# Transformer block with causal linear attention and group-routed mixture of experts

A Trainium2 kernel in raw Bass, and a series of changes to it. Each change is traced through the code, then its result is given.

The kernel runs 16 batches of 512 tokens through layer norm, causal linear attention in four 128-token chunks, a second layer norm and a routed mixture of experts. Each engine walks its own list from `program(engine)`, which joins a prologue, a repeated step with fixed batch lags and an epilogue. All weights but the router's arrive in pieces through `staging` and are split into high and low parts, so that products with them are sums of three matmuls. PSUM banks are handed over by counts: `filled` rises as the Tensor engine writes, and `drained` rises per bank as a reader empties it. Semaphores with values from tables such as `FILLED` and `USES` order all engines and DMAs.

## The inputs

The reference program's inputs, by name, type and shape:

~~~text
L0_attn_x: float32 [16, 512, 256]
L0_attn_Wq: float32 [256, 256]
L0_attn_Wk: float32 [256, 256]
L0_attn_Wv: float32 [256, 256]
L0_attn_Wo: float32 [256, 256]
L0_ffn_gate_w: float32 [8, 256]
L0_ffn_correction_bias: float32 [8]
L0_ffn_Wg: float32 [8, 256, 128]
L0_ffn_Wu: float32 [8, 256, 128]
L0_ffn_Wd: float32 [8, 128, 256]
L0_ffn_Wg_s: float32 [256, 128]
L0_ffn_Wu_s: float32 [256, 128]
L0_ffn_Wd_s: float32 [128, 256]
~~~

## The kernel

This version passes the check below. Parts that the changes do not touch are left out, as marked.

~~~python
import concourse.bass as bass
from concourse import mybir
from contextlib import ExitStack
import numpy as np
B, S, D = 16, 512, 256
H, DH = 16, 16
E, FF = 8, 128
GROUPS, TOP_GROUPS, TOP_K = 4, 2, 4
ROUTE_SCALE = 2.5
LN_EPS, ATT_EPS, ROUTE_EPS = 1e-5, 1e-8, 1e-20
P = 128
SUBS = S // P
RG = P // SUBS
KC = D // P
MH = P // DH
PAIRS = H // 2
PER_G = E // GROUPS
SLOTS = E + 1
HALF = SUBS // 2
ET, HR, CW, SM, XB = 3, 3, 4, 8, 3
BANKS = 6
WARM = 16
BEGIN, END = 3, B
STEP = {
    "PE": """
        up.5.3 wo.1.2 wo.0.2 down.0.3 down.1.3 scores.1.1 gate.6.3 down.2.3 gate.8.3 up.8.3 gate.7.3 up.7.3
# ... lines 27 to 55 left out
FIRST = {
# ... lines 57 to 82 left out
    "DVE": """
# ... lines 84 to 87 left out
        ln2_apply.0.0 mask.6.1 mask.8.1 mask.10.1 turn.3.0 turn.2.0 state.1.1 cum.1.1 mask.14.1 mask.12.1
        den.0.1 den.1.1 gate.1.0 spread.0.1 turn.0.2 router.0.0 mult.0.1 gate.2.0 gate.0.0 turn.1.2 route.0.0
        rank0.0.0 up.0.0 spread.1.1 rank1.0.0 q.0.2 k.0.2 q_split.0.2 mult.1.1 cum.0.2 up.1.0 k.1.2 cum.1.2 q.1.2 mask.2.2
        mask.3.2 up.2.0 mask.0.2 mask.1.2 den.0.2 gate.4.0 gate.3.0 den.1.2 state.0.2 gate.5.0 up.5.0 up.3.0
        up.4.0
        """,
    "SP": """
        load_x.0.0 consts.0.0 piece.0.0 piece.1.0 piece.2.0 load_x.0.1 piece.3.0 piece.4.0 piece.5.0 piece.6.0
        piece.7.0 load_x.0.2 piece.8.0 piece.9.0 cw_store.0.0 cw_load.3.0 cw_load.0.0 cw_load.2.0 cw_load.1.0
        cw_load.5.0 cw_load.4.0 cw_load.7.0 cw_load.6.0
        """,
}
LAST = {
    "PE": """
# ... lines 102 to 145 left out
BANK = {
# ... lines 147 to 155 left out
BANKED = ("turn", "v", "k", "q", "k_turn", "state", "scores", "o", "wo", "router", "gate", "up")
def entries(text):
    return [(name, int(i), int(n)) for name, i, n in (entry.split(".") for entry in text.split())]
def program(engine):
    step = entries(STEP[engine])
    middle = [(name, i, t - lag) for t in range(BEGIN, END) for name, i, lag in step if 0 <= t - lag < B]
    return entries(FIRST[engine]) + middle + entries(LAST[engine])
def slot_weights(i, b):
    return (i + 1) % SLOTS if b == B - 1 else i
def fills(name, i):
    if name == "scores":
        return [("scores", 4 * i + g) for g in range(4)]
    if name == "values":
        return [("o", i // 2)] if i % 2 == 0 else []
    return [(name, i)] if name in BANKED else []
def nth(engine, names, per=1):
    count, table = 0, {}
    for name, i, b in program(engine):
        if name in names:
            count += per
            table[name, i, b] = count
    return table
def nth_of(engine, name, i, per=1):
    batches = [b for other, j, b in program(engine) if (other, j) == (name, i)]
    return {b: per * (n + 1) for n, b in enumerate(batches)}
def fill_counts():
    count, table = 0, {}
    for name, i, b in program("PE"):
        if name == "scores":
            for g in range(4):
                count += 1
                table["scores", 4 * i + g, b] = count
        elif name in BANKED or name in ("values", "inter"):
            count += 1
            table[name, i, b] = count
    return table
def bank_uses():
    count, table = [0] * BANKS, {}
    for name, i, b in program("PE"):
        for use in fills(name, i):
            count[BANK[use]] += 1
            table[use + (b,)] = count[BANK[use]]
    return table
FILLED, USES = fill_counts(), bank_uses()
TURNED = [{b for name, j, b in program("PE") if (name, j) == part} for part in (("turn", 0), ("turn", 2), ("k_turn", 0))]
def linear_attention_moe(nc, x, w_qkvo, w_gate_up, w_down, w_router, bias, consts, out):
    f32, f32r = mybir.dt.float32, mybir.dt.float32r
    ALU, ACT, AX = mybir.AluOpType, mybir.ActivationFunctionType, mybir.AxisListType
    ctx = ExitStack()
    with ctx:
        def sb(name, shape, dt=f32):
            return ctx.enter_context(nc.sbuf_tensor(name, shape, dt))
        def ps(name, shape):
            return ctx.enter_context(nc.psum_tensor(name, shape, f32))
        def sem(name):
            return ctx.enter_context(nc.semaphore(name))
# ... lines 212 to 251 left out
        def compared(n):
            return compare[:, 0:SUBS * n, 0:2 * n].rearrange("p (s a) (t b) -> p s a t b", s=SUBS, t=2)
# ... lines 254 to 264 left out
        et = sb("et", [P, ET, S])
        h_hi, h_lo = (sb(f"h_{n}", [P, HR, S], f32r) for n in ("hi", "lo"))
        bank = [ps(f"bank{i}", [P, S]) for i in range(BANKS)]
        y_bank = [ps(f"y_bank{i}", [P, 2, D]) for i in range(2)]
        cw_dram = nc.dram_tensor("cw_dram", [2, E, S], f32, kind="Internal").ap()
        x_dram = [nc.dram_tensor(f"x{i}_dram", [2, SUBS * D, P], f32, kind="Internal").ap() for i in (1, 2)]
        k_dram = nc.dram_tensor("k_dram", [2, KC * (SUBS - 1) * P, P], f32, kind="Internal").ap()
        x_v = x.rearrange("b (s p) d -> b p s d", p=P)
        out_v = out.rearrange("b (s p) d -> b p s d", p=P)
        small_in, zeros_set = sem("small_in"), sem("zeros_set")
        split_hi, SPLIT_HI = sem("split_hi"), nth("ACT", ("piece",))
        attn_split, SPLIT_DVE = sem("attn_split"), nth("DVE", ("piece",))
        split_lo, SPLIT_POOL = sem("split_lo"), nth("POOL", ("piece",))
        x_half = sem("x_half")
        x_loaded = [sem(f"x_loaded{i}") for i in range(XB)]
        out_sent = [sem(f"out_sent{i}") for i in range(2)]
        cw_stored = sem("cw_stored")
        cw_loaded = [sem(f"cw_loaded{i}") for i in range(CW)]
        cw_last = [sem(f"cw_last{i}") for i in range(E - CW)]
        filled = sem("filled")
        drained = [sem(f"drained{i}") for i in range(BANKS)]
        down_done, half_done = sem("down_done"), sem("half_done")
        DOWN = nth("PE", ("down",))
# ... lines 288 to 298 left out
        EXPO = nth("ACT", ("k", "q"))
# ... lines 300 to 303 left out
        UNSPLIT = min(b for _, _, b in K_HI)
# ... lines 305 to 326 left out
        GOT = [nth_of("SP", "get", i, 16) for i in range(3)]
# ... lines 328 to 330 left out
        def wait_for(eng, s, value):
            if value > shown.get((id(eng), id(s)), 0):
                eng.wait_ge(s, value)
                shown[id(eng), id(s)] = value
        def wait(eng, s, table, name, i, b):
            if b >= 0:
                wait_for(eng, s, table[name, i, b])
        def wait_filled(eng, name, i, b):
            wait(eng, filled, FILLED, name, i, b)
        def wait_drained(eng, name, i, b):
            if b >= 0:
                wait_for(eng, drained[BANK[name, i]], USES[name, i, b])
        def wait_free(eng, use, b):
            n = USES[use + (b,)] - 1
            if n > 0:
                wait_for(eng, drained[BANK[use]], n)
        def wait_blocks(eng, i, b):
            n = BLOCKED["blocks", i, b] - 1
            if n > 0:
                wait_for(eng, put_done, 64 * n)
            else:
                for j in range(4):
                    wait_filled(eng, "scores", j, UNSPLIT - 1)
        def wait_weighed(eng, i, b):
            if ("weigh", i, b) in WEIGHED:
                wait_for(eng, weighed, WEIGHED["weigh", i, b])
            else:
                wait_for(eng, weighed_dve, WEIGHED_DVE["weigh", i, b])
        def wait_h_lo(eng, i, b):
            if ("split", i, b) in H_LO:
                wait_for(eng, h_lo_done, H_LO["split", i, b])
            else:
                wait_for(eng, h_lo_dve, H_LO_DVE["split", i, b])
        def cw_extra(k):
            return scores[:, k - CW, :, :].rearrange("p a q -> p (a q)")
        def cw_buffer(eng, i, b):
            k = slot_weights(i, b) - 1
            if b == B - 1 and k >= CW:
                wait_for(eng, cw_last[k - CW], 16)
                return cw_extra(k)
            n = E * b + k
            wait_for(eng, cw_loaded[n % CW], 16 * (n // CW + 1))
            return cw_all[:, n % CW, :]
        def wait_at(eng, i, b):
            if b < 0:
                return
            if ("at", i, b) in AT_LO:
                wait_for(eng, at_lo_done, AT_LO["at", i, b])
            else:
                wait_for(eng, at_lo_pool, AT_POOL["at", i, b])
        def wait_normal(eng, which, b):
            for i in (2 * which, 2 * which + 1):
                if b in TURNED[which]:
                    wait_drained(eng, "turn", i, b)
                else:
                    wait_for(eng, taken_lo, TAKEN_LO["take", i, b])
        def slot(b, e, n):
            return divmod(SLOTS * b + e - n, SLOTS)
        GU = 2 * KC * FF
# ... lines 390 to 392 left out
        PIECES = [(w_qkvo[:, kc], 4 * D, wa_hi[:, kc], wa_lo[:, kc]) for kc in range(KC)]
# ... lines 394 to 403 left out
        NP, NS = len(PIECES), len(staging)
        staged = [sem(f"staged{n}") for n in range(NP)]
        GATE_PIECE = [KC + i // 2 for i in range(SLOTS)]
        DOWN_PIECE = [KC + (SLOTS + 1) // 2 + i // 4 for i in range(SLOTS)]
        def wait_split(eng, n):
            if ("piece", n, 0) in SPLIT_DVE:
                wait_for(eng, attn_split, SPLIT_DVE["piece", n, 0])
            else:
                wait_for(eng, split_lo, SPLIT_POOL["piece", n, 0])
        block = ctx.enter_context(nc.Block())
        @block.sync
        def _(sp):
            def load_x(b):
                wait_drained(sp, "wo", 0, b - XB)
                wait_drained(sp, "wo", 1, b - XB)
                if b == 0:
                    sp.dma_start(x_in[0][:, 0:HALF, :], x_v[0][:, 0:HALF, :]).then_inc(x_half, 16)
                    sp.dma_start(x_in[0][:, HALF:SUBS, :], x_v[0][:, HALF:SUBS, :]).then_inc(x_loaded[0], 16)
                else:
                    sp.dma_start(x_in[b % XB][:, :, :], x_v[b]).then_inc(x_loaded[b % XB], 16)
            for name, i, b in program("SP"):
                if name == "load_x":
                    load_x(b)
                elif name == "consts":
                    sp.dma_start(cst[:, :], consts).then_inc(small_in, 16)
                    sp.dma_start(bias_sb[:, :], bias.partition_broadcast(P)).then_inc(small_in, 16)
                    sp.dma_start(wr[:, :, :], w_router).then_inc(small_in, 16)
                elif name == "piece":
                    if i >= NS:
                        wait_split(sp, i - NS)
                    src, cols, _, _ = PIECES[i]
                    sp.dma_start(staging[i % NS][:, 0:cols], src).then_inc(staged[i], 16)
                elif name == "cw_store":
                    sp.wait_ge(cw_turned, b + 1)
                    for g in range(SUBS):
                        sp.dma_start(cw_dram[b % 2][:, g * P:(g + 1) * P], cw_t[RG * g:RG * g + E, :])\
                            .then_inc(cw_stored, 16)
                elif name == "cw_load":
                    sp.wait_ge(cw_stored, 64 * b + 64)
                    if b == 0:
                        for n in range(NS, NP):
                            wait_split(sp, n)
                    if b == B - 1 and i >= CW:
                        for j in range(SUBS):
                            wait_filled(sp, "values", j, b)
                        dst, landed_sem = cw_extra(i), cw_last[i - CW]
                    else:
                        if E * b + i >= CW:
                            before, j = divmod(E * b + i - CW, E)
                            wait_weighed(sp, j + 1, before)
                        dst, landed_sem = cw_all[:, i % CW, :], cw_loaded[i % CW]
                    sp.dma_start(dst, cw_dram[b % 2, i].partition_broadcast(P)).then_inc(landed_sem, 16)
                elif name == "put":
                    sp.wait_ge(blocked, BLOCKED["blocks", i, b])
                    n = 2 * KC * (SUBS - 1) * P // 64 if i == 2 else SUBS * D // 32
                    for g in range(4):
# ... lines 460 to 463 left out
                elif name == "get":
                    sp.wait_ge(put_done, PUT["put", i, b])
                    if i == 2:
                        wait_filled(sp, "state", 0, b - 1)
                        wait_filled(sp, "state", 1, b - 1)
                        sp.dma_start(k_tok[:, :, :, :].rearrange("p m c d -> p (m c) d"),
                                     k_dram[b % 2].rearrange("(n p) d -> p n d", p=P)).then_inc(got[2], 16)
                    else:
                        sp.dma_start(landed[i].rearrange("p s k n -> p (s k) n"),
                                     x_dram[i][b % 2].rearrange("(n p) d -> p n d", p=P)).then_inc(got[i], 16)
                elif name == "store":
                    for j in range(2):
                        half = slice(j * HALF, (j + 1) * HALF)
                        sp.wait_ge(y_drained, Y_DRAINED["result", 0, b] - 1 + j)
                        sp.dma_start(out_v[b][:, half, :], x_mid[b % 2][:, half, :]).then_inc(out_sent[b % 2], 16)
            sp.wait_ge(out_sent[0], 32 * (B // 2))
            sp.wait_ge(out_sent[1], 32 * (B // 2))
        @block.scalar
        def _(act):
            def weights_high(n):
                _, cols, hi, _ = PIECES[n]
                act.wait_ge(staged[n], 16)
                nc.scalar.activation(hi, staging[n % NS][:, 0:cols], ACT.Copy).then_inc(split_hi, 1)
            act.wait_ge(zeros_set, 1)
            nc.scalar.activation(warm[:, :], power, ACT.Tanh)
            for name, i, b in program("ACT"):
# ... lines 490 to 525 left out
                elif name == "v":
                    if b == 0:
                        act.wait_ge(zeros_set, 2)
                    act.wait_ge(filled, FILLED["v", i, b])
                    for j in range(4):
# ... lines 531 to 537 left out
                elif name in ("k", "q"):
                    e = int(name == "q")
                    act.wait_ge(filled, FILLED[name, i, b])
                    wait_drained(act, name, 1 - i, b if i == 1 else b - 1)
                    nc.scalar.activation(expo[:, e, :], bank[BANK[name, i]][:, :], ACT.Relu, scale=-1.0)\
                        .then_inc(relu_done, 1)
                    act.wait_ge(relu_done, EXPO[name, i, b])
                    nc.scalar.activation(expo[:, e, :], expo[:, e, :], ACT.Exp, scale=-1.0)\
                        .then_inc(exp_done, 1)
                elif name == "q_split":
                    act.wait_ge(drained[BANK["q", i]], USES["q", i, b])
                    if b == 0:
                        act.wait_ge(small_in, 48)
                    wait_filled(act, "scores", 11 - 8 * i, b if i == 1 else b - 1)
                    wait_filled(act, "scores", 15 - 8 * i, b if i == 1 else b - 1)
                    dst = q_hi[:, :, :] if ("k_split", i, b) in K_HI else q_half
                    for j in range(2):
                        nc.scalar.activation(dst[:, j, :], qf[:, i, :], ACT.Copy,
                                             scale=cst[:, C_EO + j:C_EO + j + 1]).then_inc(q_half_done, 1)
                elif name == "k_split":
                    act.wait_ge(drained[BANK["k", i]], USES["k", i, b])
# ... lines 559 to 567 left out
                elif name == "mask":
                    if b == 0:
                        wait_split(act, KC + (i % SM) // 2)
                    act.wait_ge(filled, FILLED["scores", i, b])
                    wait_filled(act, "values", (i // 4 - 2) % 4, b if i >= 8 else b - 1)
# ... lines 573 to 597 left out
                elif name == "split":
# ... lines 599 to 603 left out
                    wait(act, down_done, DOWN, "down", e, before)
                    nc.scalar.activation(h_hi[:, i % HR, :], et[:, i % ET, :], ACT.Copy).then_inc(h_hi_done, 1)
        @block.gpsimd
        def _(pool):
            nc.gpsimd.memset(power, -0.5).then_inc(zeros_set, 1)
            nc.gpsimd.memset(v_win[:, :, :, 1, :], 0.0).then_inc(zeros_set, 1)
            nc.gpsimd.memset(cw[:, :, :], 0.0).then_inc(zeros_set, 1)
            pool.wait_ge(zeros_set, 1)
            for name, i, b in program("POOL"):
                if name == "piece":
                    pool.wait_ge(split_hi, SPLIT_HI["piece", i, 0])
                    _, cols, hi, lo = PIECES[i]
                    nc.gpsimd.tensor_tensor(lo, staging[i % NS][:, 0:cols], hi.bitcast(f32), ALU.subtract)\
                        .then_inc(split_lo, 1)
                elif name == "rstd1":
                    pool.wait_ge(var1_ready, VAR1["ln1_stats", 0, b])
                    wait(pool, norm1_ready, NORM1, "ln1_apply", 0, b - 1)
                    nc.gpsimd.tensor_tensor(rstd1[:, :], veps1[:, :], power, ALU.pow).then_inc(rstd1_ready, 1)
                    pool.wait_ge(rstd1_ready, b + 1)
                    nc.gpsimd.tensor_tensor(shift1[:, :], minus_mean[:, :], rstd1[:, :], ALU.mult)\
                        .then_inc(shift_ready, 1)
                elif name == "take":
                    pool.wait_ge(taken_hi, TAKEN_HI["take", i, b])
                    dst, hi = (xa_lo, xa_hi) if i < 2 else (xt_lo[b % 2], xt_hi[b % 2])
                    nc.gpsimd.tensor_tensor(dst[:, i % 2, :].rearrange("p (s n) -> p s n", n=P),
                                            landed[i // 2][:, :, i % 2, :],
                                            hi[:, i % 2, :].bitcast(f32).rearrange("p (s n) -> p s n", n=P),
                                            ALU.subtract).then_inc(taken_lo, 1)
                elif name == "k_split":
                    pool.wait_ge(k_hi_done, K_HI["k_split", i, b])
                    nc.gpsimd.tensor_tensor(k_lo[:, i, :], kf[:, i, :], k_hi[:, i, :].bitcast(f32), ALU.subtract)\
                        .then_inc(k_lo_done, 1)
                elif name == "rstd2":
                    pool.wait_ge(var2_ready, VAR2["ln2_stats", 0, b])
                    wait(pool, norm2_ready, NORM2, "ln2_apply", 0, b - 1)
                    nc.gpsimd.tensor_tensor(rstd2[:, :], veps2[:, :], power, ALU.pow).then_inc(rstd2_ready, 1)
                elif name == "qk":
                    pool.wait_ge(cum_done, CUM["cum", i, b])
                    pool.wait_ge(drained[BANK["q", i]], USES["q", i, b])
                    nc.gpsimd.tensor_tensor(cum[:, i, :], cum[:, i, :], qf[:, i, :], ALU.mult).then_inc(qk_done, 1)
                elif name == "mask":
                    pool.wait_ge(drained[BANK["scores", i]], USES["scores", i, b])
                    nc.gpsimd.tensor_tensor(scores[:, i % SM, :, :], scores[:, i % SM, :, :],
                                            causal.unsqueeze(1).broadcast_to([P, 4, P]), ALU.mult).then_inc(masked, 1)
                elif name == "at":
                    pool.wait_ge(at_hi_done, AT_HI["at", i, b])
                    nc.gpsimd.tensor_tensor(at_lo[:, i, :], num_t[:, i, :], at_hi[:, i, :].bitcast(f32), ALU.subtract)\
                        .then_inc(at_lo_pool, 1)
                elif name == "weigh":
                    weights = cw_buffer(pool, i, b)
                    pool.wait_ge(drained[BANK["up", i]], USES["up", i, b])
                    nc.gpsimd.tensor_tensor(et[:, i % ET, :], et[:, i % ET, :], weights, ALU.mult).then_inc(weighed, 1)
                elif name == "split":
                    pool.wait_ge(h_hi_done, H_HI["split", i, b])
                    nc.gpsimd.tensor_tensor(h_lo[:, i % HR, :], et[:, i % ET, :], h_hi[:, i % HR, :].bitcast(f32),
                                            ALU.subtract).then_inc(h_lo_done, 1)
        @block.vector
        def _(dve):
            pair = sig_c[:, :, :].rearrange("p s (g t) -> p s g t", t=PER_G)
            own = [0]
            def link(ins):
                own[0] += 1
                ins.then_inc(chain, 1)
                dve.wait_ge(chain, own[0])
            def layernorm_stats(src, mv, veps, ready, loaded=None, value=0):
                for s in range(SUBS):
                    if loaded is not None and s == HALF:
                        dve.wait_ge(loaded, value)
                    last = nc.vector.bn_stats(stats[:, s, :], src[:, s, :])
                link(last)
                for j in range(SUBS):
                    last = nc.vector.bn_aggr(mv[:, j, :], stats[:, j, :])
                link(last)
                nc.vector.tensor_scalar(veps[:, :], mv[:, :, 1], LN_EPS, None, ALU.add).then_inc(ready, 1)
            def beaten(values, n, cmp, before, rank):
                other = values.unsqueeze(2).broadcast_to([P, SUBS, n, n])
                own_v = values.unsqueeze(3).broadcast_to([P, SUBS, n, n])
                nc.vector.tensor_tensor(cmp[:, :, :, 0, :], other, own_v, ALU.is_gt)
                link(nc.vector.tensor_tensor(cmp[:, :, :, 1, :], other, own_v, ALU.is_equal))
                link(nc.vector.tensor_tensor(cmp[:, :, :, 1, :], cmp[:, :, :, 1, :],
                                             before.unsqueeze(1).broadcast_to([P, SUBS, n, n]), ALU.mult))
                link(nc.vector.tensor_reduce(rank[:, :, :], cmp[:, :, :, :, :].rearrange("p s a t b -> p (s a) (t b)"),
                                             AX.X, ALU.add))
            link(nc.vector.memset(compare[:, :, DH:DH + 1], ATT_EPS))
            for name, i, b in program("DVE"):
                if name == "piece":
                    _, cols, hi, lo = PIECES[i]
                    dve.wait_ge(split_hi, SPLIT_HI["piece", i, 0])
                    nc.vector.tensor_tensor(lo, staging[i][:, 0:cols], hi.bitcast(f32), ALU.subtract)\
                        .then_inc(attn_split, 1)
                elif name == "ln1_stats":
                    if b == 0:
                        dve.wait_ge(x_half, 16)
                        layernorm_stats(x_in[0], mv1, veps1, var1_ready, x_loaded[0], 16)
                    else:
                        dve.wait_ge(x_loaded[b % XB], 16 * (b // XB + 1))
                        wait(dve, shift_ready, SHIFT, "rstd1", 0, b - 1)
                        layernorm_stats(x_in[b % XB], mv1, veps1, var1_ready)
                    nc.vector.tensor_scalar(minus_mean[:, :], mv1[:, :, 0], -1.0, None, ALU.mult)\
                        .then_inc(var1_ready, 1)
                elif name == "ln1_apply":
                    dve.wait_ge(shift_ready, SHIFT["rstd1", 0, b])
                    for s in range(SUBS):
                        last = nc.vector.tensor_scalar(norm1[:, s, :], x_in[b % XB][:, s, :], rstd1[:, s:s + 1],
                                                       shift1[:, s:s + 1], ALU.mult, ALU.add)
                    last.then_inc(norm1_ready, 1)
                    dve.wait_ge(small_in, 48)
                elif name == "turn":
                    dve.wait_ge(turn_hi, TURN_HI["turn", i, b])
                    dst, hi = (xa_lo, xa_hi) if i < 2 else (xt_lo[b % 2], xt_hi[b % 2])
                    nc.vector.tensor_tensor(dst[:, i % 2, :], bank[BANK["turn", i]][:, :],
                                            hi[:, i % 2, :].bitcast(f32), ALU.subtract)\
                        .then_inc(drained[BANK["turn", i]], 1)
# ... lines 717 to 757 left out
                        last = nc.vector.transpose(blocks[:, j * n:(j + 1) * n], src[:, j, 0:n])
                    last.then_inc(blocked, 1)
                elif name == "state":
                    dve.wait_ge(filled, FILLED["state", i, b])
                    wait_filled(dve, "inter", 2 * i, b - 1)
                    wait_filled(dve, "inter", 2 * i + 1, b - 1)
                    nc.vector.tensor_tensor(st[:, i, :, :].rearrange("p c (g n) -> p c g n", g=4),
                                            bank[BANK["state", i]][:, 0:(SUBS - 1) * 2 * DH]
                                            .rearrange("p (c n) -> p c n", n=2 * DH).unsqueeze(2)
                                            .broadcast_to([P, SUBS - 1, 4, 2 * DH]),
                                            block_mask.rearrange("p (g n) -> p g n", g=4).unsqueeze(1)
                                            .broadcast_to([P, SUBS - 1, 4, 2 * DH]), ALU.mult)\
                        .then_inc(drained[BANK["state", i]], 1)
                    dve.wait_ge(drained[BANK["state", i]], USES["state", i, b])
                    nc.vector.tensor_tensor(st[:, i, 1, :], st[:, i, 0, :], st[:, i, 1, :], ALU.add)\
                        .then_inc(state_done, 1)
                    dve.wait_ge(state_done, 2 * STATE["state", i, b] - 1)
                    nc.vector.tensor_tensor(st[:, i, 2, :], st[:, i, 1, :], st[:, i, 2, :], ALU.add)\
                        .then_inc(state_done, 1)
                elif name == "cum":
                    dve.wait_ge(drained[BANK["k", i]], USES["k", i, b])
                    wait(dve, rden_spread, SPREAD, "spread", i, b - 1)
                    nc.vector.tensor_tensor_scan(cum[:, i, :], one.broadcast_to([P, S]), kf[:, i, :], 0.0,
                                                 ALU.mult, ALU.add).then_inc(cum_done, 1)
                elif name == "mask":
                    if b == 0:
                        wait_split(dve, KC + (i % SM) // 2)
                    dve.wait_ge(filled, FILLED["scores", i, b])
                    wait_filled(dve, "values", (i // 4 - 2) % 4, b if i >= 8 else b - 1)
                    nc.vector.tensor_tensor(scores[:, i % SM, :, :],
                                            bank[BANK["scores", i]][:, :].rearrange("p (h q) -> p h q", h=4),
                                            causal.unsqueeze(1).broadcast_to([P, 4, P]), ALU.mult)\
                        .then_inc(drained[BANK["scores", i]], 1)
                elif name == "den":
# ... lines 792 to 818 left out
                elif name == "wo":
                    dve.wait_ge(filled, FILLED["wo", i, b])
                    if b >= 2:
                        dve.wait_ge(out_sent[b % 2], 32 * (b // 2))
                    elif b == 0:
                        wait_split(dve, NS - 1)
                    else:
                        wait_split(dve, NS - 2)
                    nc.vector.tensor_tensor(x_mid[b % 2][:, 2 * i:2 * i + 2, :],
                                            bank[BANK["wo", i]][:, :].rearrange("p (s d) -> p s d", s=2),
# ... lines 829 to 844 left out
                elif name == "router":
                    dve.wait_ge(filled, FILLED["router", 0, b])
                    wait(dve, expn_done, EXPN, "route", 0, b - 1)
                    nc.vector.transpose(logit[:, :, :].rearrange("p s e -> p (s e)"), bank[BANK["router", 0]][:, 0:P])\
                        .then_inc(drained[BANK["router", 0]], 1)
                elif name == "route":
                    dve.wait_ge(expn_done, EXPN["route", 0, b])
                    link(nc.vector.tensor_scalar(sig_c[:, :, :], sig[:, :, :], 1.0, None, ALU.add))
                    link(nc.vector.reciprocal(sig[:, :, :], sig_c[:, :, :]))
                    link(nc.vector.tensor_tensor(sig_c[:, :, :], sig[:, :, :],
                                                 bias_sb[:, :].unsqueeze(1).broadcast_to([P, SUBS, E]), ALU.add))
                    link(nc.vector.tensor_tensor(g_sum[:, :, :], pair[:, :, :, 0], pair[:, :, :, 1], ALU.add))
                    beaten(g_sum[:, :, :], GROUPS, g_cmp, before_g, g_rank)
# ... lines 858 to 863 left out
                elif name == "rank1":
                    if b == 0:
                        dve.wait_ge(zeros_set, 3)
                    link(nc.vector.scalar_tensor_tensor(w_sel[:, :, :], e_rank[:, :, :], TOP_K - 0.5, sig[:, :, :],
                                                        ALU.is_lt, ALU.mult))
# ... lines 869 to 871 left out
                    nc.vector.scalar_tensor_tensor(cw[:, :, 0:E], w_sel[:, :, :], ROUTE_SCALE,
                                                   w_rec[:, :].unsqueeze(2).broadcast_to([P, SUBS, E]),
                                                   ALU.mult, ALU.mult).then_inc(cw_ready, 1)
                    dve.wait_ge(cw_ready, CW_READY["rank1", 0, b])
                    if b > 0:
# ... lines 877 to 898 left out
                elif name == "result":
                    for j in range(2):
# ... lines 901 to 904 left out
                        xm = x_mid[b % 2][:, 2 * j:2 * j + 2, :]
                        nc.vector.tensor_tensor(xm, xm, y_bank[j][:, :, :], ALU.add).then_inc(y_drained, 1)
        @block.tensor
        def _(pe):
            def product(dst, lhs, rhs, first, last, shared=False):
                (lh, ll), (rh, rl) = lhs, rhs
                for n, (l, r) in enumerate(((lh, rh), (lh, rl), (ll, rh))):
                    ins = nc.tensor.matmul(dst, l, r, start=first and n == 0, stop=last and n == 2,
                                           skip_group_check=shared)
                return ins
            def cols(parts, *index):
                return tuple(p[index] for p in parts)
            WA, WG, WD = (wa_hi, wa_lo), (wg_hi, wg_lo), (wd_hi, wd_lo)
            XA, AT = (xa_hi, xa_lo), (at_hi, at_lo)
            ALL = slice(None)
            pe.wait_ge(small_in, 48)
            for n in range(WARM):
                nc.tensor.transpose(bank[BANK["turn", 0]][:, 0:P], ident, ident)
            for name, i, b in program("PE"):
                XT = (xt_hi[b % 2], xt_lo[b % 2])
                for use in fills(name, i):
                    wait_free(pe, use, b)
                if name in BANKED and name != "scores":
                    bk = bank[BANK[name, i]]
                if name in ("gate", "up"):
# ... lines 930 to 936 left out
                elif name == "down":
                    wait_h_lo(pe, i, b)
                    if i == 0:
                        wait(pe, y_drained, Y_DRAINED, "result", 0, b - 1)
                    if b == 0:
                        wait_split(pe, DOWN_PIECE[i])
# ... lines 943 to 994 left out
                elif name == "state":
                    if b in TURNED[2]:
                        pe.wait_ge(drained[BANK["k_turn", i]], USES["k_turn", i, b])
                    else:
                        pe.wait_ge(got[2], GOT[2][b])
                    pe.wait_ge(drained[BANK["v", 0]], USES["v", 0, b])
                    pe.wait_ge(drained[BANK["v", 1]], USES["v", 1, b])
                    for c in range(SUBS - 1):
                        for g in range(4):
                            rows = slice(32 * g, 32 * g + 32)
                            last = nc.tensor.matmul(
                                bk[rows, c * 2 * DH:(c + 1) * 2 * DH].rearrange("p (t d) -> p t d", d=DH),
                                k_tok[:, i, c, rows], v_win[:, c, i * 4 + g, 0:3:2, :],
                                start=True, stop=True, skip_group_check=True)
                    last.then_inc(filled, 1)
                elif name == "scores":
                    m, c0 = i // 2, 2 * (i % 2)
                    if ("k_split", m, b) in K_LO:
                        pe.wait_ge(k_lo_done, K_LO["k_split", m, b])
                        pe.wait_ge(q_lo_done, Q_LO["q_split", m, b])
# ... lines 1015 to 1047 left out
                elif name == "inter":
                    m = i // 2
                    pe.wait_ge(drained[BANK["q", m]], USES["q", m, b])
                    for c in ((1,), (2, 3))[i % 2]:
                        if c == 1:
                            pe.wait_ge(drained[BANK["state", m]], USES["state", m, b])
                        else:
                            pe.wait_ge(state_done, 2 * STATE["state", m, b] - 3 + c)
                        for g in range(4):
                            rows = slice(32 * g, 32 * g + 32)
                            last = nc.tensor.matmul(bank[BANK["o", m]][rows, c * P:(c + 1) * P], st[:, m, c - 1, rows],
                                                    qf[:, m, c * P:(c + 1) * P], start=False, stop=True,
                                                    skip_group_check=True)
                    last.then_inc(filled, 1)
                elif name == "router":
                    wait_normal(pe, 1, b)
                    whole = [t.bitcast(f32) for t in (XT[0][:, :, :], XT[1][:, :, :])] if b in TURNED[1] else [None]
                    for n, src in enumerate(whole):
                        for kc in range(KC):
                            for s in range(SUBS):
                                rhs = landed[1][:, s, kc, :] if src is None else src[:, kc, s * P:(s + 1) * P]
                                last = nc.tensor.matmul(bk[RG * s:RG * s + RG, 0:P], wr[:, kc, :], rhs,
                                                        start=(n == 0 and kc == 0),
                                                        stop=(n == len(whole) - 1 and kc == KC - 1),
                                                        skip_group_check=True)
                    last.then_inc(filled, 1)
C_IDENT = 0
C_CAUSAL = C_IDENT + P
C_BLOCK = C_CAUSAL + P
C_EO = C_BLOCK + P
C_TIE_E = C_EO + 2
C_TIE_G = C_TIE_E + E * E
C_ONE = C_TIE_G + GROUPS * GROUPS
CONST_COLS = C_ONE + 1
def constants():
    c = np.zeros((P, CONST_COLS), np.float32)
    p = np.arange(P)
    c[:, C_IDENT:C_IDENT + P] = np.eye(P)
    c[:, C_CAUSAL:C_CAUSAL + P] = p[None, :] >= p[:, None]
    c[:, C_BLOCK:C_BLOCK + P] = (p[:, None] // DH) == (p[None, :] // DH)
    c[:, C_EO] = (p // DH) % 2 == 0
    c[:, C_EO + 1] = (p // DH) % 2 == 1
    for at, n in ((C_TIE_E, E), (C_TIE_G, GROUPS)):
        c[:, at:at + n * n] = (np.arange(n)[None, :] < np.arange(n)[:, None]).reshape(-1)
    c[:, C_ONE] = 1.0
    return c
def kernel(**inputs):
# ... lines 1095 to 1102 left out
    arrays = {
        "x": g["attn_x"],
        "w_qkvo": qkvo.reshape(KC, P, 4 * D).transpose(1, 0, 2),
        "w_gate_up": gu.reshape(P, SLOTS * 2 * KC * FF),
        "w_down": down.transpose(1, 0, 2).reshape(P, SLOTS * D),
        "w_router": np.pad(g["ffn_gate_w"], ((0, RG - E), (0, 0))).T.reshape(KC, P, RG).transpose(1, 0, 2),
        "bias": g["ffn_correction_bias"],
        "consts": constants(),
    }
    nc = bacc.Bacc("TRN2", target_bir_lowering=False, num_devices=1, dynamic_dma_scratch_size=512)
    ins, args = {}, []
    for name, v in arrays.items():
        v = np.ascontiguousarray(v)
        ins[f"in_{name}"] = v
        args.append(nc.dram_tensor(f"in_{name}", v.shape, mybir.dt.from_np(v.dtype), kind="ExternalInput").ap())
    args.append(nc.dram_tensor("out_y", (B, S, D), mybir.dt.float32, kind="ExternalOutput").ap())
# ... lines 1119 to 1122 left out
~~~

## The check

Each version is built for the chip and then run in the instruction-level simulator with its race detector on. The run must end, and the outputs must be finite and agree with the reference within bounds. A version can fail by a data race (a PSUM bank conflict among them), a semaphore race, a deadlock, NaN or inf, wrong values, a read of memory that it has not written, or a refusal by the build. The simulator fills memory that was never written with NaN and refuses most reads of bytes that still belong to an earlier tile.

## Change 1, to the kernel above

~~~diff
--- before.py
+++ after.py
@@ -92,7 +92,7 @@
         up.4.0
         """,
     "SP": """
-        load_x.0.0 consts.0.0 piece.0.0 piece.1.0 piece.2.0 load_x.0.1 piece.3.0 piece.4.0 piece.5.0 piece.6.0
+        load_x.0.0 consts.0.0 piece.0.0 piece.1.0 small.0.0 piece.2.0 load_x.0.1 piece.3.0 piece.4.0 piece.5.0 piece.6.0
         piece.7.0 load_x.0.2 piece.8.0 piece.9.0 cw_store.0.0 cw_load.3.0 cw_load.0.0 cw_load.2.0 cw_load.1.0
         cw_load.5.0 cw_load.4.0 cw_load.7.0 cw_load.6.0
         """,
@@ -271,7 +271,7 @@
         k_dram = nc.dram_tensor("k_dram", [2, KC * (SUBS - 1) * P, P], f32, kind="Internal").ap()
         x_v = x.rearrange("b (s p) d -> b p s d", p=P)
         out_v = out.rearrange("b (s p) d -> b p s d", p=P)
-        small_in, zeros_set = sem("small_in"), sem("zeros_set")
+        cst_in, small_in, zeros_set = sem("cst_in"), sem("small_in"), sem("zeros_set")
         split_hi, SPLIT_HI = sem("split_hi"), nth("ACT", ("piece",))
         attn_split, SPLIT_DVE = sem("attn_split"), nth("DVE", ("piece",))
         split_lo, SPLIT_POOL = sem("split_lo"), nth("POOL", ("piece",))
@@ -425,7 +425,8 @@
                 if name == "load_x":
                     load_x(b)
                 elif name == "consts":
-                    sp.dma_start(cst[:, :], consts).then_inc(small_in, 16)
+                    sp.dma_start(cst[:, :], consts).then_inc(cst_in, 16)
+                elif name == "small":
                     sp.dma_start(bias_sb[:, :], bias.partition_broadcast(P)).then_inc(small_in, 16)
                     sp.dma_start(wr[:, :, :], w_router).then_inc(small_in, 16)
                 elif name == "piece":
@@ -547,7 +548,7 @@
                 elif name == "q_split":
                     act.wait_ge(drained[BANK["q", i]], USES["q", i, b])
                     if b == 0:
-                        act.wait_ge(small_in, 48)
+                        act.wait_ge(cst_in, 16)
                     wait_filled(act, "scores", 11 - 8 * i, b if i == 1 else b - 1)
                     wait_filled(act, "scores", 15 - 8 * i, b if i == 1 else b - 1)
                     dst = q_hi[:, :, :] if ("k_split", i, b) in K_HI else q_half
@@ -707,7 +708,7 @@
                         last = nc.vector.tensor_scalar(norm1[:, s, :], x_in[b % XB][:, s, :], rstd1[:, s:s + 1],
                                                        shift1[:, s:s + 1], ALU.mult, ALU.add)
                     last.then_inc(norm1_ready, 1)
-                    dve.wait_ge(small_in, 48)
+                    dve.wait_ge(cst_in, 16)
                 elif name == "turn":
                     dve.wait_ge(turn_hi, TURN_HI["turn", i, b])
                     dst, hi = (xa_lo, xa_hi) if i < 2 else (xt_lo[b % 2], xt_hi[b % 2])
@@ -848,6 +849,8 @@
                     nc.vector.transpose(logit[:, :, :].rearrange("p s e -> p (s e)"), bank[BANK["router", 0]][:, 0:P])\
                         .then_inc(drained[BANK["router", 0]], 1)
                 elif name == "route":
+                    if b == 0:
+                        dve.wait_ge(small_in, 32)
                     dve.wait_ge(expn_done, EXPN["route", 0, b])
                     link(nc.vector.tensor_scalar(sig_c[:, :, :], sig[:, :, :], 1.0, None, ALU.add))
                     link(nc.vector.reciprocal(sig[:, :, :], sig_c[:, :, :]))
@@ -917,7 +920,7 @@
             WA, WG, WD = (wa_hi, wa_lo), (wg_hi, wg_lo), (wd_hi, wd_lo)
             XA, AT = (xa_hi, xa_lo), (at_hi, at_lo)
             ALL = slice(None)
-            pe.wait_ge(small_in, 48)
+            pe.wait_ge(cst_in, 16)
             for n in range(WARM):
                 nc.tensor.transpose(bank[BANK["turn", 0]][:, 0:P], ident, ident)
             for name, i, b in program("PE"):
@@ -1061,6 +1064,8 @@
                     last.then_inc(filled, 1)
                 elif name == "router":
                     wait_normal(pe, 1, b)
+                    if b == 0:
+                        pe.wait_ge(small_in, 32)
                     whole = [t.bitcast(f32) for t in (XT[0][:, :, :], XT[1][:, :, :])] if b in TURNED[1] else [None]
                     for n, src in enumerate(whole):
                         for kc in range(KC):
~~~

The load of `cst` gets its own semaphore `cst_in`, the loads of `bias_sb` and `wr` move to a later `small` entry that raises `small_in`, and the waits are divided accordingly. Two things are to be checked: whether every first read of `wr` and `bias_sb` is ordered after `small_in` reaches 32, and whether every read of `cst` is ordered after `cst_in` reaches 16.

`wr` is read in `router`, and `bias_sb` in `route`. Each is loaded by one DMA of `small` that adds 16 to `small_in`, so 32 is the whole sum; the Trainium skill's page "DMA: Bandwidth & Descriptors" states that only the full count means all data landed. In batch 0 `pe.wait_ge(small_in, 32)` precedes the router matmuls and `dve.wait_ge(small_in, 32)` precedes the add of `bias_sb`. Ahead of `small.0.0` stand `load_x.0.0`, `consts.0.0` and pieces 0 and 1. `load_x` does not wait for a negative batch, and a piece waits only from `NS` up. `wait_split(dve, NS - 2)` names a piece, so `NS` is at least 2. The 32 is reached.

One DMA fills `cst` and adds 16 to `cst_in`. The Tensor engine waits for 16 before its first transpose on `ident`. `q_split` waits before it uses `cst` as a scale. The Vector engine waits at the end of `ln1_apply`; its `mask` and `state` also wait for `filled`, raised behind the Tensor engine's wait. Pool's `mask` waits for a drained `scores` bank, so it follows that fill. The Vector engine's `cum` waits for a drained `k` bank and its `route` stands behind `router`, so they follow a fill too.

Verdict: it passes the check.

Result: the version passed the check.

## Change 2, to the kernel above

~~~diff
--- before.py
+++ after.py
@@ -471,13 +471,17 @@
                     else:
                         sp.dma_start(landed[i].rearrange("p s k n -> p (s k) n"),
                                      x_dram[i][b % 2].rearrange("(n p) d -> p n d", p=P)).then_inc(got[i], 16)
+                elif name == "store" and b == B - 1:
+                    for j in range(SUBS):
+                        sp.wait_ge(y_drained, Y_DRAINED["result", 0, b] - 1 + j)
+                        sp.dma_start(out_v[b][:, j, :], x_mid[b % 2][:, j, :]).then_inc(out_sent[b % 2], 16)
                 elif name == "store":
                     for j in range(2):
                         half = slice(j * HALF, (j + 1) * HALF)
                         sp.wait_ge(y_drained, Y_DRAINED["result", 0, b] - 1 + j)
                         sp.dma_start(out_v[b][:, half, :], x_mid[b % 2][:, half, :]).then_inc(out_sent[b % 2], 16)
             sp.wait_ge(out_sent[0], 32 * (B // 2))
-            sp.wait_ge(out_sent[1], 32 * (B // 2))
+            sp.wait_ge(out_sent[1], 32 * (B // 2) + 32)
         @block.scalar
         def _(act):
             def weights_high(n):
~~~

The last batch's store becomes four DMAs of one row block each, each behind its own `y_drained` value, and the final wait on `out_sent[1]` rises by 32. Two things are to be checked: whether the increments of `out_sent[1]` total `32 * (B // 2) + 32`, and whether `result` raises `y_drained` to every value that the four stores wait for.

`out_sent[1]` counts the odd batches: 1, 3, and so on to 15, which is eight. Seven of them store two halves, 7 × 32 = 224. Batch 15 would issue four DMAs of 16, which is 64. The total of 288 equals `32 * (B // 2) + 32`, so the final wait matches the increments, provided that all four DMAs are issued.

`result` loops `for j in range(2)` and adds 1 to `y_drained` for each half. Over 16 batches that is 32. The two-half store waits for `Y_DRAINED["result", 0, b] - 1 + j` with `j` 0 and 1, the counts after the first and second half; for batch 15 these are 31 and 32. The new loop runs `j` over `SUBS`, which is 4, so it asks for 31, 32, 33 and 34.

The first two stores go out. The third needs 33 while the last `result` has left `y_drained` at 32, and no instruction that adds to it remains. The sync engine stops there. `out_sent[1]` can reach only 224 + 32 = 256, and the final wait for 288 is never even issued.

Verdict: it deadlocks.

Result: the version deadlocked.

~~~text
DeadlockException: Deadlock detected!
simulate(): machine quiescent with 5 timeline(s) still parked — deadlock:
  Core 0: SP is stuck at I-906 (DMACopy, kernel.py:477): y_drained (Sem160) is 32 and must be >= 33. Everything found on this core that adds to it has run; DVE I-7950 (TensorTensor, kernel.py:910) is the last in program order.
  Core 0: PE is stuck at I-17702 (EventSemaphore, just after kernel.py:916): barrier_Pool_Activation_PE_DVE_SP_release (Sem97) is 0 and must be >= 1. PL I-17709 (EventSemaphore) would add 4, but comes 1 instruction after I-17708, where PL is stuck.
  Core 0: DVE is stuck at I-17704 (EventSemaphore, just after kernel.py:910): barrier_Pool_Activation_PE_DVE_SP_release (Sem97) is 0 and must be >= 1. PL I-17709 (EventSemaphore) would add 4, but comes 1 instruction after I-17708, where PL is stuck.
[cut]
~~~

## Change 3, on top of change 1

~~~diff
--- before.py
+++ after.py
@@ -548,7 +548,7 @@
                 elif name == "q_split":
                     act.wait_ge(drained[BANK["q", i]], USES["q", i, b])
                     if b == 0:
-                        act.wait_ge(cst_in, 16)
+                        act.wait_ge(small_in, 48)
                     wait_filled(act, "scores", 11 - 8 * i, b if i == 1 else b - 1)
                     wait_filled(act, "scores", 15 - 8 * i, b if i == 1 else b - 1)
                     dst = q_hi[:, :, :] if ("k_split", i, b) in K_HI else q_half
@@ -849,8 +849,6 @@
                     nc.vector.transpose(logit[:, :, :].rearrange("p s e -> p (s e)"), bank[BANK["router", 0]][:, 0:P])\
                         .then_inc(drained[BANK["router", 0]], 1)
                 elif name == "route":
-                    if b == 0:
-                        dve.wait_ge(small_in, 32)
                     dve.wait_ge(expn_done, EXPN["route", 0, b])
                     link(nc.vector.tensor_scalar(sig_c[:, :, :], sig[:, :, :], 1.0, None, ALU.add))
                     link(nc.vector.reciprocal(sig[:, :, :], sig_c[:, :, :]))
~~~

The first batch's `q_split` waits for `small_in` at 48 instead of `cst_in` at 16, and `route` loses its own wait on `small_in`. Two things are to be checked: whether `route`'s read of `bias_sb` is still ordered after its load through `router` and `expn_done`, and whether `small_in` reaches the value that `q_split` waits for.

`route` reads `bias_sb`. In `FIRST["DVE"]` the entry `router.0.0` stands ahead of `route.0.0`, and it waits for `filled` at `FILLED["router", 0, b]`. The Tensor engine raises that count with the last router matmul, issued behind `pe.wait_ge(small_in, 32)`. The Vector engine thus passes `router.0.0` only once both small loads have landed, and `route` is still ordered without its own wait.

`small_in` receives 16 from the load of `bias_sb` and 16 from the load of `wr`, once each. The load of `cst` adds to `cst_in`. The most that `small_in` can hold is 32, and `q_split` in batch 0 asks for 48.

The Scalar engine stops there, ahead of the activations that write `q_hi` or `q_half` and raise `q_half_done`. Its queue is strict FIFO, so no later `k` or `q` raises `exp_done` either. The Tensor engine's `scores` of batch 0 need the split q, so attention, `wo`, routing and every `result` are cut off. The sync engine then waits at `cw_store.0.0` for `cw_turned`, with nothing left to raise `small_in`. The kernel deadlocks.

Verdict: it deadlocks.

Result: the version deadlocked.

~~~text
DeadlockException: Deadlock detected!
simulate(): machine quiescent with 44 timeline(s) still parked — deadlock:
  core 0 I-2742: parked on SemWait { wait: SyncWait { sync_type: semaphore, id: 126, ant_name: Some("drained4"), wait_mode: sem_ge_imm, wait_value: Some(2), wait_reg: None }, receive_overhead_ns: 35 }
  core 0 I-2744: parked on DeviceAcquire { device: Engine { engine: Pool, component: WAIT_STAGE }, role: OTHER, parts: DeviceParts { mask: 65535, mode: 0 } }
  core 0 I-2746: parked on DeviceAcquire { device: Engine { engine: Pool, component: WAIT_STAGE }, role: OTHER, parts: DeviceParts { mask: 65535, mode: 0 } }
  core 0 I-2748: parked on DeviceAcquire { device: Engine { engine: Pool, component: WAIT_STAGE }, role: OTHER, parts: DeviceParts { mask: 65535, mode: 0 } }
[cut]
~~~
